# A change to a kernel

A Trainium2 kernel in raw Bass. Each change is traced through the code before it is run; then its result is given, and at the end why.

## The inputs

From the reference program:

~~~python
kernel_name = 'mk_sandwich_d1_jaxref_r4_36db59'
~~~

The reference program's inputs, by name, type and shape:

~~~text
L0_attn_x: float32 [8, 512, 512]
L0_attn_W_dkv: float32 [512, 128]
L0_attn_b_dkv: float32 [128]
L0_attn_W_dq: float32 [512, 128]
L0_attn_b_dq: float32 [128]
L0_attn_W_uk: float32 [128, 0]
L0_attn_b_uk: float32 [0]
L0_attn_W_uv: float32 [128, 512]
L0_attn_b_uv: float32 [512]
L0_attn_W_uq: float32 [128, 0]
L0_attn_b_uq: float32 [0]
L0_attn_W_qr: float32 [128, 512]
L0_attn_b_qr: float32 [512]
L0_attn_W_kr: float32 [512, 512]
L0_attn_b_kr: float32 [512]
L0_attn_W_o: float32 [512, 512]
L0_attn_b_o: float32 [512]
L0_ffn_SU_ug: float32 [512]
L0_ffn_SU_dp: float32 [2048]
L0_ffn_Wscale_ug: float32 [4096]
L0_ffn_Wscale_dp: float32 [512]
L0_ffn_W_up: float32 [2048, 512]
L0_ffn_W_gate: float32 [2048, 512]
L0_ffn_W_down: float32 [512, 2048]
~~~

## The kernel

This version passes the check below. Parts that the changes do not touch are left out, as marked.

~~~python
from contextlib import ExitStack
import numpy as np
import concourse.bass as bass
from concourse import mybir
F32 = mybir.dt.float32
F16 = mybir.dt.float16
U32 = mybir.dt.uint32
ALU = mybir.AluOpType
ACT = mybir.ActivationFunctionType
AX = mybir.AxisListType
RMAX = bass.bass_isa.ReduceOp.max
P = 128
NB, S, D = 8, 512, 512
T = S // P
KT = D // P
NH, DH = 16, 32
HG = P // DH
NG = NH // HG
INTER = 2048
NJ = INTER // P
HALF = 256
STACK = 3 * DH
EPS = 1e-5
PASSES = ((0, 0), (0, 1), (1, 0))
W_TOP = 16.0
D_TOP = 256.0
Q_SHIFT, K_SHIFT = 2.0 ** -17, 2.0 ** -4
V_SHIFT = 2.0 ** -12
MAX_SHIFT = 2.0 ** 15
# ... lines 30 to 36 stand in the diff
        out += [("gate", f), ("up", f)]
        if f >= 2:
            out.append(("down", f - 2))
        if f == NJ + 2:
            out += [("fin", 0, 0), ("fin", 0, 1)]
    return out + [("down", 2 * NJ - 2), ("down", 2 * NJ - 1), ("fin", 1, 0), ("fin", 1, 1)]
FILL = (
    "01010102021101000002",
    "0101001001001001001100010010010010001001001001100",
    "0101001001001001001100010010010010001001001001100",
    "0101001001001001001100010010010010001001001001100",
    "01010010010010010011000101001001001001001001102",
    "01020200002020210",
)
def att_steps():
    start = [("x", 0), ("x", 1), ("xn", 0), ("xn", 1), ("ln1", 0), ("x", 2), ("ln1", 1), ("x", 3), ("xn", 2), ("xn", 3),
             ("ln1", 2), ("ln1", 3), ("c", 1), ("c", 0), ("v", 0), ("v", 1), ("v", 2), ("v", 3), ("proj", 0, 0), ("proj", 0, 1)]
    groups = []
    for g in range(NG):
        out = [("stack", g, w, j) for w in range(2) for j in range(2)]
# ... lines 57 to 73 left out
def weave(plan, ffn, ahead):
# ... lines 75 to 80 left out
    for step in plan:
# ... lines 82 to 84 left out
        elif isinstance(step, int):
# ... lines 86 to 94 left out
BOTH = weave(PLAN, FFN, AHEAD)
HEAD = [(d, s) for d, s in BOTH if d == 0]
REST = [(0, s) for s in FFN[AHEAD:]]
ITEMS = [s for s in ATT if s[0] in ("ln1", "c", "v", "proj", "stack", "smax", "maxrow", "st", "o", "ln2")]
ITEM = {s: n for n, s in enumerate(ITEMS)}
IPB = len(ITEMS) // 2
assert len(ITEMS) % 2 == 0
SCRATCH = [s for s in ATT if s[0] in ("xn", "proj", "norm", "on")]
SCR = {s: n for n, s in enumerate(SCRATCH)}
NS = len(SCRATCH)
NST = NG * 2 * T * 2
NAV = NG * 2 * T
def setup_block(nc, a, ps, ps16, sem, sb, w):
    with ExitStack() as stage:
        def tmp(name, shape, dt=F32):
            return sb(name, shape, dt, stage)
        scale = w["scale"]
        nat = [tmp("nat0", [P, NJ, D]), tmp("nat1", [P, NJ, D])]
        fly = tmp("fly", [P, 2048])
# ... lines 114 to 123 stand in the diff
        ws_up = tmp("ws_up", [P, NJ])
        ws_gate = tmp("ws_gate", [P, NJ])
        ws_dp = tmp("ws_dp", [P, KT])
        prod = tmp("prod", [P, NJ])
        m_own = tmp("m_own", [P, C_N])
        m_all = tmp("m_all", [P, C_N])
        m_bias = tmp("m_bias", [P, 8])
        bound = tmp("bound", [P, C_N])
        inv = tmp("inv", [P, C_N])
        one = tmp("one", [P, 8])
# ... lines 134 to 146 stand in the diff
        s_whi, s_wlo = sem("s_whi"), sem("s_wlo")
# ... lines 148 to 164 stand in the diff
            sp.dma_start(attr[:, A_KR:A_KR + KT, :], a["W_kr"].rearrange("(k p) n -> p k n", p=P)).then_inc(s_attw, 16)
            sp.dma_start(attr[:, A_O:A_O + KT, :], a["W_o"].rearrange("(k p) n -> p k n", p=P)).then_inc(s_attw, 16)
            sp.dma_start(attr[:, A_DQ, :].rearrange("p (k n) -> p k n", k=KT),
                         a["W_dq"].rearrange("(k p) n -> p k n", p=P)).then_inc(s_attw, 16)
            sp.dma_start(attr[:, A_DKV, :].rearrange("p (k n) -> p k n", k=KT),
                         a["W_dkv"].rearrange("(k p) n -> p k n", p=P)).then_inc(s_attw, 16)
            sp.dma_start(attr[:, A_QR, :], a["W_qr"]).then_inc(s_attw, 16)
            sp.dma_start(attr[:, A_UV, :], a["W_uv"]).then_inc(s_attw, 16)
            for m, (name, s) in enumerate((("W_up", s_up), ("W_gate", s_gate))):
                src = a[name].rearrange("(i p) n -> p i n", p=P)
# ... lines 175 to 181 stand in the diff
        def _(pool):
            nc.gpsimd.memset(ident32[:], 0.0).then_inc(s_pool, 1)
            nc.gpsimd.memset(w["ident"][:], 0.0).then_inc(s_pool, 1)
            pool.wait_ge(s_pool, 2)
# ... lines 186 to 212 stand in the diff
                sc.dma_start(dst, a[name].partition_broadcast(P)).then_inc(s_bias, 16)
            small = [(b_uv_col[:], a["b_uv"].rearrange("(k p) -> p k", p=P)),
                     (c_raw[:, 0:1], a["b_dq"].rearrange("(p o) -> p o", o=1)),
                     (c_raw[:, 1:2], a["b_dkv"].rearrange("(p o) -> p o", o=1)),
                     (su_ug[:], a["SU_ug"].rearrange("(k p) -> p k", p=P)),
                     (su_dp[:], a["SU_dp"].rearrange("(k p) -> p k", p=P)),
                     (ws_up[:], a["Wscale_ug"][0:INTER].rearrange("(k p) -> p k", p=P)),
                     (ws_gate[:], a["Wscale_ug"][INTER:2 * INTER].rearrange("(k p) -> p k", p=P)),
                     (ws_dp[:], a["Wscale_dp"].rearrange("(k p) -> p k", p=P)),
                     (w["rope"][:], a["rope"].rearrange("i (t p) d -> p i t d", p=P)),
# ... lines 223 to 231 stand in the diff
                nonlocal hp
                for i in range(n_tiles):
                    sc.wait_ge(s_hp, hp + 1)
# ... lines 235 to 242 stand in the diff
                        if tc >= 4:
# ... lines 244 to 270 stand in the diff
                done += len(stages(m))
                pe.wait_ge(s_add, done)
                pe.wait_ge(s_sub, done)
                for q in range(4):
                    if tr >= 4:
                        pe.wait_ge(s_tc, tr - 3)
                    for i in range(4):
                        blk = (i * 4 + q) if m < 2 else (q * 4 + i)
                        mm = nc.tensor.transpose(ps[:, tr % 4, i * P:(i + 1) * P], natural(m, c)[:, blk * P:(blk + 1) * P],
                                                 ident32[:])
                    mm.then_inc(s_tp, 1)
                    tr += 1
# ... lines 283 to 288 stand in the diff
                                         start=True, stop=True).then_inc(s_hp, 1)
                        hp += 1
# ... lines 291 to 297 stand in the diff
        def _(dve):
            chain = [0]
            def link(ins):
                chain[0] += 1
                ins.then_inc(s_own, 1)
                dve.wait_ge(s_own, chain[0])
            ts, tt_, stt = nc.vector.tensor_scalar, nc.vector.tensor_tensor, nc.vector.scalar_tensor_tensor
            def biggest(out_, in_, ax=AX.X):
                link(nc.vector.tensor_reduce(out_, in_, ax, ALU.max, apply_absolute_value=True))
            link(nc.vector.memset(w["ones"][:], 1.0))
            for pick, rows, value in ((w["pick_q"], (0, 64), ROW_SHIFT), (w["pick_k"], (32, 96), 1.0)):
                link(nc.vector.memset(pick[:], 0.0))
                for r in rows:
                    link(nc.vector.memset(pick[r:r + 1, :], value))
            link(nc.vector.memset(m_own[:], 0.0))
            link(nc.vector.memset(one[:], 1.0))
            dve.wait_ge(s_small, 16 * 10)
            dve.wait_ge(s_bias, 16 * 3)
            for k in range(KT):
                link(ts(b_uv_rep[:, k, :], had[:], 0.0, b_uv_col[:, k:k + 1], ALU.mult, ALU.add))
            nc.vector.memset(one[:], 1.0).then_inc(s_bo, 1)
            link(tt_(prod[:], ws_up[:], ws_gate[:], ALU.mult))
            link(tt_(prod[:], prod[:], su_dp[:], ALU.mult))
            dve.wait_ge(s_attw, 16 * 6)
            for col, lo, n in ((C_KR, A_KR, KT), (C_O, A_O, KT), (C_DQ, A_DQ, 1), (C_DKV, A_DKV, 1), (C_QR, A_QR, 1),
                               (C_UV, A_UV, 1)):
# ... lines 324 to 340 stand in the diff
                link(ts(bound[:, cs], bound[:, cs], 1e-30, None, ALU.max))
                link(ts(bound[:, cs].bitcast(U32), bound[:, cs].bitcast(U32), 0x7F800000, None, ALU.bitwise_and))
                link(nc.vector.reciprocal(inv[:, cs], bound[:, cs]))
# ... lines 344 to 351 stand in the diff
                     op0=ALU.mult, op1=ALU.max))
            scale_of(C_KR, W_TOP)
            link(ts(m_bias[:, 2:3], m_bias[:, 1:2], sc1(C_DQ), 2.0 ** -22, ALU.mult, ALU.mult))
            link(tt_(bound[:, C_QR:C_QR + 1], m_bias[:, 2:3], m_all[:, C_QR:C_QR + 1], ALU.max))
            scale_of(C_QR, W_TOP)
# ... lines 357 to 381 stand in the diff
            bias_rows(w["bias_qk"], b512[:, 0, :], (32, 96), sc1(C_KR), 1.0)
            bias_rows(w["bias_qk"], b512[:, 1, :], (0, 64), m_bias[:, 6:7], 1.0)
            link(ts(m_bias[:, 7:8], m_bias[:, 4:5], sc1(C_O), None, ALU.mult))
            bias_rows(w["bias_o"], bo, (0, 64), m_bias[:, 7:8], 1.0 / ROW_SHIFT)
            link(ts(w["eps_y"][:], m_bias[:, 7:8], m_bias[:, 7:8], EPS, ALU.mult, ALU.mult))
            link(ts(w["exp_scale"][:], bound[:, C_DQ:C_DQ + 1], bound[:, C_QR:C_QR + 1], 1.0 / W_TOP ** 2,
                    ALU.mult, ALU.mult))
# ... lines 389 to 404 stand in the diff
                for i in range(n_tiles):
                    hi, lo = dst(i)
                    dve.wait_ge(s_whi, hp + 1)
                    stt(out=lo, in0=ps[:, 4 + hp % 4, :], scalar=fac(i), in1=hi, op0=ALU.mult,
                        op1=ALU.subtract).then_inc(s_wlo, 1)
                    hp += 1
            def up_low(m, c):
# ... lines 412 to 443 stand in the diff
    with ctx:
        def sb(name, shape, dt, where=ctx):
            return where.enter_context(nc.sbuf_tensor(name, shape, dt))
        def sem(name):
            return ctx.enter_context(nc.semaphore(name))
        ps = ctx.enter_context(nc.psum_tensor("ps", [P, 8, 512], F32))
        ps16 = ps[:].bitcast(F16)
        att_w = sb("att_w", [P, A_N, 2, 512], F16)
        up_w = sb("up_w", [P, KT, 2, INTER], F16)
        gate_w = sb("gate_w", [P, KT, 2, INTER], F16)
        down_w = sb("down_w", [P, NJ, 2, D], F16)
        att_raw = att_w[:].rearrange("p a b n -> p (a b n)").bitcast(F32).rearrange("p (a n) -> p a n", a=A_N)
        down_raw = down_w[:].rearrange("p a b n -> p (a b n)").bitcast(F32).rearrange("p (a n) -> p a n", a=NJ)
        bias_qk = sb("bias_qk", [P, 512], F16)
        bias_o = sb("bias_o", [P, 512], F16)
        pick_q = sb("pick_q", [P, P], F16)
        pick_k = sb("pick_k", [P, P], F16)
        ident = sb("ident", [P, P], F16)
        ones = sb("ones", [P, DH], F16)
        rope = sb("rope", [P, 4, T, DH], F32)
        scale = sb("scale", [P, C_N], F32)
# ... lines 465 to 467 left out
        eps_f = sb("eps_f", [P, 1], F32)
        half_gate = sb("half_gate", [P, NJ], F32)
        mhalf = sb("mhalf", [P, 1], F32)
        setup_block(nc, a, ps, ps16, sem, sb, dict(
            att_w=att_w, up_w=up_w, gate_w=gate_w, down_w=down_w, att_raw=att_raw, down_raw=down_raw,
            bias_qk=bias_qk, bias_o=bias_o, pick_q=pick_q, pick_k=pick_k, ident=ident, ones=ones, rope=rope,
            scale=scale, c_bias=c_bias, exp_scale=exp_scale, eps_y=eps_y, eps_f=eps_f,
            half_gate=half_gate, mhalf=mhalf))
        xt = sb("xt", [P, 2, D], F32)
        scr = sb("scr", [P, 2, D], F32)
        nhl = sb("nhl", [P, 2, D], F16)
        xT = sb("xT", [P, 2, KT, S], F16)
        cT = sb("cT", [P, 2, 2, S], F16)
        tok = sb("tok", [P, 2, T, HG, STACK], F16)
        mtok = sb("mtok", [P, T, HG, DH], F16)
        kT = sb("kT", [P, HG, S], F16)
        qT = sb("qT", [P, HG, S], F16)
        v = sb("v", [P, T, 2, D], F16)
        p32 = sb("p32", [P, 2, 512], F32)
        pr = sb("pr", [P, 2, 2, HG, HALF], F16)
        oT = sb("oT", [P, NG, 2, S], F16)
        x2T = sb("x2T", [P, 2, KT, S], F16)
        act = sb("act", [P, 2, HALF], F32)
        hid = sb("hid", [P, 2, 2, HALF], F16)
        yt = sb("yt", [P, 2, D], F32)
# ... lines 493 to 505 left out
        work = [ps[:, 0, :], ps[:, 1, :]]
        work16 = [ps16[:, 0, :], ps16[:, 1, :]]
        o_acc, den_acc = ps[:, 2, :], ps[:, 3, :]
        ffn_ps = [ps[:, 4, :], ps[:, 5, :]]
        down_ps = [ps[:, 6, :], ps[:, 7, :]]
        credit = {}
        def counted(name, per_batch):
            s = sem(name)
# ... lines 514 to 550 left out
        init_own = sem("init_own")
        primed = sem("primed")
        tok_init = sem("tok_init")
# ... lines 554 to 560 left out
        def run(eng, parts):
            def steps(b, plan):
                for delta, step in plan:
                    if step[0] in parts:
                        parts[step[0]](b + delta, *step[1:])
# ... lines 566 to 570 left out
        def _(sp):
            for s, n in credit.values():
                sp.sem_inc(s, n)
            sp.sem_inc(primed, 1)
# ... lines 575 to 577 left out
            def load_x(b, r):
                k = r % 2
                if r < 2:
                    sp.wait_ge(*of(ln2_norm, T, b - 1, T - 2 + r))
                    sp.wait_ge(*of(y_out[k], 16 * T // 2, b - 1, 16 * T // 2 - 1))
                elif r < T + 2:
                    sp.wait_ge(*of(ln1_norm, T, b, r - 2))
                else:
                    sp.wait_ge(*of(ln2_norm, T, b, r - 2 - T))
                    sp.wait_ge(*of(y_out[k], 16 * T // 2, b, 15))
                sp.dma_start(xt[:, k, :], x_v[b, r % T]).then_inc(x_in[k], 16)
# ... lines 589 to 594 left out
            def oy(b, t):
                sp.wait_ge(*of(y_ready, T, b, t))
                sp.dma_start(y_v[b, t], xt[:, t % 2, :]).then_inc(y_out[t % 2], 16)
# ... lines 598 to 600 left out
            def gate(b, f):
                if f % NJ == 8:
                    for tt in range(2):
                        n = 2 * (f // NJ) + tt
                        sp.wait_ge(*of(y_out[tt], 16 * T // 2, b, 16 * (n // 2) + 15))
                        sp.wait_ge(*of(out_done[tt], 16 * T // 2, b, 16 * (n // 2) - 1))
                        sp.dma_start(yt[:, tt, :], y_v[b, n]).then_inc(y_in[tt], 16)
            def fin(b, hf, tt):
                sp.wait_ge(*of(fin_done, T, b, 2 * hf + tt))
                sp.dma_start(out_v[b, 2 * hf + tt], yt[:, tt, :]).then_inc(out_done[tt], 16)
            run(sp, dict(x=x, proj=proj, oy=oy, on=on, gate=gate, fin=fin))
            for k in range(2):
                sp.wait_ge(*of(out_done[k], 16 * T // 2, NB - 1, 16 * T // 2 - 1))
                sp.wait_ge(*of(y_out[k], 16 * T // 2, NB - 1, 16 * T // 2 - 1))
        @block.tensor
        def _(pe):
            pe.wait_ge(primed, 1)
            pe.wait_ge(tok_init, 3)
            def item(b, step, *after):
                k = bank(step)
                pe.wait_ge(freed[k], (b + 1) * IPB + ITEM[step] // 2)
                other = [ITEM[s] // 2 + 1 for s in after if bank(s) != k]
                if other:
                    pe.wait_ge(freed[1 - k], (b + 1) * IPB + max(other))
                return k
            def transposes(b, step, split):
                k = item(b, step)
                pe.wait_ge(*of(scr_free, NS, b, SCR[split]))
                for part in range(2):
                    for kt in range(KT):
                        col = (part * KT + kt) * P
                        mm = nc.tensor.transpose(work16[k][:, col:col + P], nhl[:, part, kt * P:(kt + 1) * P], ident[:])
                mm.then_inc(filled[k], 1)
# ... lines 634 to 637 left out
            def c(b, w):
                step = ("c", w)
                k = item(b, step, ("ln1", T - 2), ("ln1", T - 1))
                for kt in range(KT):
                    for n, (pw, px) in enumerate(PASSES):
                        mm = nc.tensor.matmul(work[k], att_w[:, A_DQ + w, pw, kt * P:(kt + 1) * P], xT[:, px, kt, :],
                                              start=kt == n == 0, stop=kt == KT - 1 and n == 2)
                mm.then_inc(filled[k], 1)
            def v_(b, t):
                step = ("v", t)
                k = item(b, step, ("c", 1))
                for n, (pc, pw) in enumerate(PASSES):
                    mm = nc.tensor.matmul(work[k], cT[:, 1, pc, t * P:(t + 1) * P], att_w[:, A_UV, pw, :],
                                          start=n == 0, stop=n == 2)
                mm.then_inc(filled[k], 1)
            def proj(b, g, w):
# ... lines 654 to 660 left out
                for t in range(T):
                    for kt in range(KT if w == 0 else 1):
                        for pa, pw in PASSES:
                            lhs = xT[:, pa, kt, t * P:(t + 1) * P] if w == 0 else cT[:, 0, pa, t * P:(t + 1) * P]
                            tile = A_KR + kt if w == 0 else A_QR
                            mm = nc.tensor.matmul(work[k][:, t * P:(t + 1) * P], lhs, att_w[:, tile, pw, cols],
                                                  start=False, stop=True, skip_group_check=True)
                mm.then_inc(filled[k], 1)
            def stack(b, g, w, j):
# ... lines 670 to 672 left out
                for hh in range(2):
                    for t in range(T):
                        col = (hh * T + t) * P
                        mm = nc.tensor.transpose(work16[k][0:STACK, col:col + P], tok[:, w, t, 2 * j + hh, :], ident[:])
                mm.then_inc(filled[k], 1)
# ... lines 678 to 682 left out
            def maxrow(b, g, j):
# ... lines 684 to 686 left out
                for hh in range(2):
                    for t in range(T):
                        col = (hh * T + t) * P
                        mm = nc.tensor.transpose(work16[k][STACK:P, col:col + P], mtok[:, t, 2 * j + hh, :], ident[:])
                mm.then_inc(filled[k], 1)
            def st(b, g, u, j):
# ... lines 693 to 695 left out
                for hh in range(2):
                    mm = nc.tensor.matmul(work[k][:, hh * HALF:(hh + 1) * HALF], kT[:, 2 * j + hh, kt * P:(kt + 1) * P],
                                          qT[:, 2 * j + hh, qh * HALF:(qh + 1) * HALF], start=True, stop=True)
                mm.then_inc(filled[k], 1)
            def av(b, g, u):
# ... lines 701 to 709 left out
                for i, (pv, pp) in enumerate(PASSES):
# ... lines 711 to 715 left out
                for pp in range(2):
                    for h in range(HG):
                        mm = nc.tensor.matmul(den_acc[h * DH:(h + 1) * DH, q], ones[:], pr[:, n % 2, pp, h, :],
                                              start=u == 0 and pp == 0, stop=True, skip_group_check=True)
                mm.then_inc(av_done, 1)
            def o(b, t):
# ... lines 722 to 725 left out
                for g in range(NG):
                    for n, (po, pw) in enumerate(PASSES):
                        mm = nc.tensor.matmul(work[k], oT[:, g, po, t * P:(t + 1) * P], att_w[:, A_O + g, pw, :],
                                              start=False, stop=g == NG - 1 and n == 2)
                mm.then_inc(filled[k], 1)
            def down(b, f):
                hf, j = divmod(f, NJ)
                pe.wait_ge(*of(h_lo, 2 * NJ, b, f))
                for tt in range(2):
                    if j == 0:
                        pe.wait_ge(*of(fin_done, T, b, 2 * hf + tt - 2))
                    for n, (ph, pw) in enumerate(PASSES):
                        mm = nc.tensor.matmul(down_ps[tt], hid[:, f % 2, ph, tt * P:(tt + 1) * P], down_w[:, j, pw, :],
                                              start=j == n == 0, stop=j == NJ - 1 and n == 2)
                mm.then_inc(down_done, 1)
            def product(b, f, half, weights):
                hf, j = divmod(f, NJ)
                for kt in range(KT):
                    for n, (pw, px) in enumerate(PASSES):
                        mm = nc.tensor.matmul(ffn_ps[f % 2][:, half * HALF:(half + 1) * HALF],
                                              weights[:, kt, pw, j * P:(j + 1) * P],
                                              x2T[:, px, kt, hf * HALF:(hf + 1) * HALF],
                                              start=kt == n == 0, stop=kt == KT - 1 and n == 2)
                return mm
            def gate(b, f):
# ... lines 751 to 755 left out
                product(b, f, 0, gate_w)
            def up(b, f):
                product(b, f, 1, up_w).then_inc(f_filled, 1)
            run(pe, dict(ln1=ln1, ln2=ln2, c=c, v=v_, proj=proj, stack=stack, smax=smax, maxrow=maxrow,
                         st=st, av=av, o=o, gate=gate, up=up, down=down))
        @block.scalar
        def _(sc):
            sc.wait_ge(primed, 1)
            sc.wait_ge(tok_init, 3)
            def got(b, step):
                k = bank(step)
                sc.wait_ge(filled[k], fill(b, step))
                return k
            def high(out_, in_, b, step):
                nc.scalar.activation(out_, in_, ACT.Copy).then_inc(part_hi, 1)
# ... lines 771 to 774 left out
            def normed_high(b, t, name, ready):
                sc.wait_ge(*of(ready, T, b, t))
                s, delta = before[name, t]
                sc.wait_ge(filled[bank(s)], fill(b + delta, s))
# ... lines 779 to 787 left out
            def v_(b, t):
                k = got(b, ("v", t))
                sc.wait_ge(*of(av_done, NAV, b - 1, NAV - 1))
                nc.scalar.activation(v[:, t, 0, :], work[k], ACT.Copy, scale=V_SHIFT).then_inc(cv_hi, 1)
            def proj(b, g, w):
                sc.wait_ge(*of(rope_sum, 2 * NG, b, 2 * g + w))
                s, bb = (("stack", g - 1, w, 1), b) if g else (("stack", NG - 1, w, 1), b - 1)
                sc.wait_ge(filled[bank(s)], fill(bb, s))
                dst = tok[:, w].rearrange("p t h (r d) -> p (t h) r d", r=3)
                dst = dst[:, :, 0:3:2, :] if w == 0 else dst[:, :, 0:2, :]
                src = scr[:, 0, :].rearrange("p (n r d) -> p n r d", r=1, d=DH).to_broadcast([P, T * HG, 2, DH])
                nc.scalar.activation(dst, src, ACT.Copy).then_inc(part_hi, 1)
            def stack(b, g, w, j):
                step = ("stack", g, w, j)
                k = got(b, step)
                nc.scalar.activation((kT, qT)[w][0:STACK, 2 * j:2 * j + 2, :].rearrange("p h s -> p (h s)"),
                                     work16[k][0:STACK, :], ACT.Copy).then_inc(freed[k], 1)
            def maxrow(b, g, j):
                step = ("maxrow", g, j)
                k = got(b, step)
                nc.scalar.activation(qT[STACK:P, 2 * j:2 * j + 2, :].rearrange("p h s -> p (h s)"),
                                     work16[k][STACK:P, :], ACT.Copy).then_inc(freed[k], 1)
            def st(b, g, u, j):
# ... lines 811 to 813 left out
                sc.wait_ge(*of(p_lo[j], NAV, b, n // 2 - 1))
                nc.scalar.activation(p32[:, j, :], work[k], ACT.Exp, scale=exp_scale[:, 0:1]).then_inc(freed[k], 1)
            def norm(b, g):
                step = ("norm", g)
                sc.wait_ge(*of(o_freed, NG, b, g))
                s = ("o", T - 1)
                sc.wait_ge(filled[bank(s)], fill(b - 1, s))
                high(oT[:, g, 0, :], scr[:, 0, :], b, step)
            def h_high(b, f):
                sc.wait_ge(*of(f_freed, 2 * NJ, b, f))
                sc.wait_ge(*of(down_done, 2 * NJ, b, f - 2))
                nc.scalar.activation(hid[:, f % 2, 0, :], act[:, f % 2, :], ACT.Copy).then_inc(h_hi, 1)
            def up(b, f):
                sc.wait_ge(*of(f_filled, 2 * NJ, b, f))
                sc.wait_ge(*of(h_lo, 2 * NJ, b, f - 2))
                nc.scalar.activation(act[:, f % 2, :], ffn_ps[f % 2][:, 0:HALF], ACT.Tanh,
                                     scale=half_gate[:, f % NJ:f % NJ + 1]).then_inc(tanh_done, 1)
                if f:
                    h_high(b, f - 1)
            def down(b, f):
# ... lines 834 to 838 left out
        def _(dve):
# ... lines 840 to 855 left out
            def stats(b, kind, n, src, st_, mv_, t, eps):
# ... lines 857 to 861 left out
                nc.vector.tensor_scalar(ve[:, row, t:t + 1], mv_[:, t, 1:2], eps, None, ALU.add).then_inc(done, 1)
# ... lines 863 to 866 left out
            def xn(b, t):
# ... lines 868 to 870 left out
                nc.vector.tensor_scalar(scr[:, k, :], xt[:, k, :], mv1[:, t, 0:1], rs[:, 0, t:t + 1],
                                        ALU.subtract, ALU.mult).then_inc(ln1_norm, 1)
            def ln1(b, t):
                k2 = got(b, ("ln1", t))
                nc.vector.tensor_copy(xT[:, :, :, t * P:(t + 1) * P],
                                      work16[k2].rearrange("p (a k n) -> p a k n", a=2, k=KT)).then_inc(freed[k2], 1)
            def c(b, w):
                k = got(b, ("c", w))
                dve.wait_ge(*of(cv_hi, 2 + T, b, w))
                nc.vector.scalar_tensor_tensor(out=cT[:, w, 1, :], in0=work[k], scalar=c_bias[:, w:w + 1],
                                               in1=cT[:, w, 0, :], op0=ALU.add, op1=ALU.subtract).then_inc(freed[k], 1)
            def v_(b, t):
                k = got(b, ("v", t))
                dve.wait_ge(*of(cv_hi, 2 + T, b, 2 + t))
                nc.vector.scalar_tensor_tensor(out=v[:, t, 1, :], in0=work[k], scalar=V_SHIFT, in1=v[:, t, 0, :],
                                               op0=ALU.mult, op1=ALU.subtract).then_inc(freed[k], 1)
            def proj(b, g, w):
# ... lines 888 to 890 left out
                src = work[k].rearrange("p (t h d) -> p t h d", t=T, h=HG)
# ... lines 892 to 896 left out
            def smax(b, g, h, t):
# ... lines 898 to 900 left out
                if (h, t) == (HG - 1, T - 1):
# ... lines 902 to 905 left out
                    nc.vector.scalar_tensor_tensor(out=mtok[:, :, :, 1], in0=mx[:], scalar=-1.0 / MAX_SHIFT,
                                                   in1=mtok[:, :, :, 0], op0=ALU.mult,
                                                   op1=ALU.subtract).then_inc(neg_max, 1)
            def st(b, g, u, j):
# ... lines 910 to 913 left out
                dst = pr[:, m % 2, :, 2 * j:2 * j + 2, :]
                hi, lo = (dst[:, i].rearrange("p h q -> p (h q)") for i in range(2))
                nc.vector.tensor_copy(hi, p32[:, j, :]).then_inc(p_hi, 1)
                if j == 1:
                    dve.wait_ge(*of(p_hi, NST, b, 2 * m + 1))
                    nc.vector.tensor_tensor(lo, p32[:, j, :], hi, ALU.subtract).then_inc(p_lo[1], 1)
            def norm(b, g):
# ... lines 921 to 923 left out
                nc.vector.tensor_tensor(scr[:, 0, :], o_acc, scr[:, 0, :], ALU.mult).then_inc(o_freed, 1)
# ... lines 925 to 928 left out
            def oy(b, t):
# ... lines 930 to 935 left out
                nc.vector.scalar_tensor_tensor(out=xt[:, kx, :], in0=work[k], scalar=rs[:, 1, t:t + 1],
                                               in1=xt[:, kx, :], op0=ALU.mult, op1=ALU.add).then_inc(freed[k], 1)
                dve.wait_ge(freed[k], fill(b, step))
                nc.vector.tensor_scalar(xt[:, kx, :], xt[:, kx, :], nmr[:, 1, t:t + 1], None,
                                        ALU.add).then_inc(y_ready, 1)
                dve.wait_ge(*of(y_ready, T, b, t))
                stats(b, "y", t, xt[:, kx, :], st3, mv3, t, EPS)
            def on(b, t):
# ... lines 944 to 946 left out
                nc.vector.tensor_scalar(scr[:, kx, :], xt[:, kx, :], mv3[:, t, 0:1], rs[:, 2, t:t + 1],
                                        ALU.subtract, ALU.mult).then_inc(ln2_norm, 1)
            def ln2(b, t):
# ... lines 950 to 952 left out
                nc.vector.tensor_copy(x2T[:, :, :, t * P:(t + 1) * P],
                                      work16[k].rearrange("p (a k n) -> p a k n", a=2, k=KT)).then_inc(freed[k], 1)
            def up(b, f):
# ... lines 956 to 959 left out
                nc.vector.scalar_tensor_tensor(out=act[:, k, :], in0=ffn_ps[k][:, HALF:2 * HALF], scalar=H_SHIFT,
                                               in1=act[:, k, :], op0=ALU.mult, op1=ALU.mult).then_inc(f_freed, 1)
            def fin(b, hf, tt):
# ... lines 963 to 972 left out
                nc.vector.tensor_scalar(yt[:, tt, :], yt[:, tt, :], nmr[:, 3, n:n + 1], None,
                                        ALU.add).then_inc(fin_done, 1)
# ... lines 975 to 977 left out
        def _(pool):
# ... lines 979 to 983 left out
            def low(b, step, out_, in_, hi):
                pool.wait_ge(*of(part_hi, NS, b, SCR[step]))
                nc.gpsimd.tensor_tensor(out_, in_, hi, ALU.subtract).then_inc(scr_free, 1)
# ... lines 987 to 996 left out
            def proj(b, g, w):
# ... lines 998 to 1003 left out
                nc.gpsimd.tensor_tensor(a1[:, :, 1, :], a1[:, :, 1, :], a2[:, :, 0, :], ALU.add).then_inc(rope_sum, 1)
                pool.wait_ge(*of(part_hi, NS, b, SCR[s]))
                dst = tok[:, w].rearrange("p t h (r d) -> p (t h) r d", r=3)
                nc.gpsimd.tensor_tensor(dst[:, :, 1 + w, :], scr[:, 0, :].rearrange("p (n d) -> p n d", d=DH),
                                        dst[:, :, 0, :], ALU.subtract).then_inc(scr_free, 1)
            def st(b, g, u, j):
# ... lines 1010 to 1013 left out
                dst = pr[:, m % 2, :, 0:2, :]
                nc.gpsimd.tensor_tensor(dst[:, 1].rearrange("p h q -> p (h q)"), p32[:, 0, :],
                                        dst[:, 0].rearrange("p h q -> p (h q)"), ALU.subtract).then_inc(p_lo[0], 1)
            def norm(b, g):
                low(b, ("norm", g), oT[:, g, 1, :], scr[:, 0, :], oT[:, g, 0, :])
            def h_low(b, f):
                pool.wait_ge(*of(h_hi, 2 * NJ, b, f))
                nc.gpsimd.tensor_tensor(hid[:, f % 2, 1, :], act[:, f % 2, :], hid[:, f % 2, 0, :],
                                        ALU.subtract).then_inc(h_lo, 1)
# ... lines 1023 to 1025 left out
            def down(b, f):
# ... lines 1027 to 1034 left out
def constants():
# ... lines 1036 to 1040 left out
    had = np.ones((1, 1), np.float32)
    while had.shape[0] < P:
        had = np.block([[had, had], [had, -had]])
# ... lines 1044 to 1058 left out
~~~

## The check

Each version is built for the chip and then run in the instruction-level simulator with its race detector on. The run must end, and the outputs must be finite and agree with the reference within bounds. A version can fail by a data race, a semaphore race, a deadlock, NaN or inf, wrong values, a read of memory that it has not written, or a refusal by the build. The simulator fills memory that was never written with NaN and refuses most reads of bytes that still belong to an earlier tile.

## Change 1, to the kernel above

~~~diff
--- before.py
+++ after.py
@@ -30,7 +30,7 @@
 H_SHIFT = 2.0 ** -14
 ROW_SHIFT = 2.0 ** 12
 A_KR, A_O, A_DQ, A_DKV, A_QR, A_UV, A_N = 0, 4, 8, 9, 10, 11, 12
-(C_DQ, C_DKV, C_QR, C_KR, C_UV, C_O, C_UP, C_GATE, C_DOWN, C_SU, C_PROD, C_N) = range(12)
+(C_DQ, C_DKV, C_QR, C_KR, C_UV, C_O, C_UP, C_GATE, C_DOWN, C_SU, C_PROD, C_CB, C_N) = range(13)
 def ffn_steps():
     out = []
     for f in range(2 * NJ):
@@ -114,10 +114,11 @@
         hadT = tmp("hadT", [P, 2048])
         ident32 = tmp("ident32", [P, P])
         had = tmp("had", [P, P])
-        b512 = hadT[:, 0:1024].rearrange("p (i n) -> p i n", n=512)
-        bo = fly[:, 0:512]
+        room = w["gate_w"][:].rearrange("p a b n -> p (a b n)").bitcast(F32)
+        b512 = room[:, 0:1024].rearrange("p (i n) -> p i n", n=512)
+        bo = room[:, 1024:1536]
         b_uv_col = tmp("b_uv_col", [P, KT])
-        b_uv_rep = fly[:, 512:1024].rearrange("p (k n) -> p k n", k=KT)
+        b_uv_rep = room[:, 1536:2048].rearrange("p (k n) -> p k n", k=KT)
         c_raw = tmp("c_raw", [P, 2])
         su_ug = tmp("su_ug", [P, KT])
         su_dp = tmp("su_dp", [P, NJ])
@@ -134,13 +135,15 @@
         up_f = tmp("up_f", [P, KT])
         gate_f = tmp("gate_f", [P, KT])
         down_f = tmp("down_f", [P, NJ])
-        split32 = hadT[:, 1024:2048].rearrange("p (i n) -> p i n", n=512)
+        split32 = fly[:, 0:1024].rearrange("p (i n) -> p i n", n=512)
+        parts = room[:, 2048:2560]
         s_attw, s_bias, s_small = sem("s_attw"), sem("s_bias"), sem("s_small")
         s_up, s_gate, s_down = sem("s_up"), sem("s_gate"), sem("s_down")
         s_own = sem("s_own")
         s_pool = sem("s_pool")
+        s_upmax = sem("s_upmax")
         s_max, s_maxall = sem("s_max"), sem("s_maxall")
-        s_bo, s_bo_used = sem("s_bo"), sem("s_bo_used")
+        s_bo, s_scales = sem("s_bo"), sem("s_scales")
         s_scaled, s_hi, s_lo = sem("s_scaled"), sem("s_hi"), sem("s_lo")
         s_add, s_sub = sem("s_add"), sem("s_sub")
         s_tp, s_tc, s_hp = sem("s_tp"), sem("s_tc"), sem("s_hp")
@@ -148,17 +151,20 @@
         s_factors = sem("s_factors")
         s_dscaled = sem("s_dscaled")
         attr = w["att_raw"]
+        down = w["down_raw"].rearrange("p a n -> p (a n)")
+        down_t = nat[0]
         CH = 4
         chunks = [(m, c) for m in range(3) for c in range(CH)]
         def natural(m, c):
-            return nat[m % 2][:, 4 * c:4 * c + 4, :].rearrange("p i n -> p (i n)")
+            if m == 2:
+                return down[:, c * INTER:(c + 1) * INTER]
+            return nat[m][:, 4 * c:4 * c + 4, :].rearrange("p i n -> p (i n)")
         def stages(m):
             return [(1, 2), (2, 1)] if m < 2 else [(1, 8), (2, 4), (4, 2), (8, 1)]
         def halves(t, m, h):
             n = 2048 // (2 * h * P)
             r = t.rearrange("p (n r q) -> p n r q", n=n, r=2)
             return r[:, :, 0, :], r[:, :, 1, :]
-        n_tr = 0
         block = stage.enter_context(nc.Block())
         @block.sync
         def _(sp):
@@ -175,7 +181,6 @@
                 for c in range(CH):
                     sp.dma_start(nat[m][:, 4 * c:4 * c + 4, :], src[:, 4 * c:4 * c + 4, :]).then_inc(s, 16)
             src = a["W_down"].rearrange("(o p) n -> p o n", p=P)
-            sp.wait_ge(s_tp, CH * 4)
             for c in range(CH):
                 sp.dma_start(natural(2, c), src[:, c, :]).then_inc(s_down, 16)
         @block.gpsimd
@@ -186,27 +191,40 @@
             for t in (ident32, w["ident"]):
                 nc.gpsimd.affine_select(out=t[:], in_=t[:], compare_op=ALU.not_equal, fill=1.0, base=0,
                                         pattern=[[-1, P]], channel_multiplier=1).then_inc(s_pool, 1)
+            k = 0
+            def differences(m):
+                nonlocal k
+                for c in range(CH):
+                    if m < 2:
+                        pool.wait_ge((s_up, s_gate)[m], 16 * CH)
+                    if k == 0:
+                        pool.wait_ge(s_upmax, 1)
+                    for i, (h, _) in enumerate(stages(m)):
+                        src, dst = (natural(m, c), fly[:]) if i % 2 == 0 else (fly[:], natural(m, c))
+                        if k:
+                            pool.wait_ge(s_add, k)
+                            pool.wait_ge(s_sub, k)
+                        x0, x1 = halves(src, m, h)
+                        nc.gpsimd.tensor_tensor(halves(dst, m, h)[1], x0, x1, ALU.subtract).then_inc(s_sub, 1)
+                        k += 1
+            differences(0)
             pool.wait_ge(s_max, 1)
             nc.gpsimd.partition_all_reduce(m_all[:, 0:C_N], m_own[:, 0:C_N], P, RMAX).then_inc(s_maxall, 1)
-            k = 0
-            for n, (m, c) in enumerate(chunks):
-                if m == 2 and c == 0:
-                    pool.wait_ge(s_max, 2)
-                    nc.gpsimd.partition_all_reduce(m_all[:, C_DOWN:C_DOWN + 1], m_own[:, C_DOWN:C_DOWN + 1], P,
-                                                   RMAX).then_inc(s_maxall, 1)
-                pool.wait_ge((s_up, s_gate, s_dscaled)[m], 16 * CH if m < 2 else c + 1)
-                for i, (h, _) in enumerate(stages(m)):
-                    src, dst = (natural(m, c), fly[:]) if i % 2 == 0 else (fly[:], natural(m, c))
-                    if i:
-                        pool.wait_ge(s_add, k)
-                    elif n:
-                        pool.wait_ge(s_add, k)
-                    if k == 0:
-                        pool.wait_ge(s_bo_used, 1)
-                    x0, x1 = halves(src, m, h)
-                    nc.gpsimd.tensor_tensor(halves(dst, m, h)[1], x0, x1, ALU.subtract).then_inc(s_sub, 1)
-                    k += 1
+            differences(1)
+            pool.wait_ge(s_add, k)
+            pool.wait_ge(s_scales, 1)
+            for n in range(A_N):
+                col = C_KR if n < A_O else C_O if n < A_DQ else {A_DQ: C_DQ, A_DKV: C_DKV, A_QR: C_QR, A_UV: C_UV}[n]
+                if n == 0:
                     pool.wait_ge(s_sub, k)
+                nc.gpsimd.tensor_scalar(split32[:, n % 2, :], attr[:, n, :], scale[:, col:col + 1], None,
+                                        ALU.mult).then_inc(s_scaled, 1)
+                pool.wait_ge(s_scaled, n + 1)
+                pool.wait_ge(s_hi, n + 1)
+                nc.gpsimd.tensor_tensor(w["att_w"][:, n, 1, :], split32[:, n % 2, :], w["att_w"][:, n, 0, :],
+                                        ALU.subtract).then_inc(s_lo, 1)
+            pool.wait_ge(s_lo, A_N)
+            differences(2)
         @block.scalar
         def _(sc):
             for dst, name in ((b512[:, 0, :], "b_kr"), (b512[:, 1, :], "b_qr"), (bo, "b_o")):
@@ -223,9 +241,10 @@
                      (had[:], a["had"])]
             for dst, src in small:
                 sc.dma_start(dst, src, allow_slow_non_contiguous=True).then_inc(s_small, 16)
-            for n in range(A_N):
-                sc.wait_ge(s_scaled, n + 1)
-                nc.scalar.activation(w["att_w"][:, n, 0, :], split32[:, n % 2, :], ACT.Copy).then_inc(s_hi, 1)
+            sc.wait_ge(s_down, 16 * CH)
+            sc.wait_ge(s_small, 16 * 10)
+            for c in range(CH):
+                nc.scalar.activation(natural(2, c), natural(2, c), ACT.Copy, scale=ws_dp[:, c:c + 1]).then_inc(s_dscaled, 1)
             hp = 0
             tc = 0
             def rotated(n_tiles, fac, dst):
@@ -235,8 +254,9 @@
                     nc.scalar.activation(dst(i)[0], ps[:, 4 + hp % 4, :], ACT.Copy, scale=fac(i)).then_inc(s_whi, 1)
                     hp += 1
             sc.wait_ge(s_factors, 1)
-            sc.wait_ge(s_lo, A_N)
             for n, (m, c) in enumerate(chunks):
+                if n == 4:
+                    sc.wait_ge(s_scales, 1)
                 for q in range(4):
                     sc.wait_ge(s_tp, tc + 1)
                     if m < 2:
@@ -244,27 +264,27 @@
                             sc.wait_ge(s_hp, tc - 3)
                         dst = hadT[:, q * 512:(q + 1) * 512]
                     else:
-                        if tc == 32:
-                            sc.wait_ge(s_wlo, 32)
-                        dst = w["down_raw"][:, 4 * q:4 * q + 4, c * P:(c + 1) * P]
+                        dst = down_t[:, 4 * q:4 * q + 4, c * P:(c + 1) * P]
                     src = ps[:, tc % 4, :] if m < 2 else ps[:, tc % 4, :].rearrange("p (i n) -> p i n", i=4)
                     nc.scalar.activation(dst, src, ACT.Copy).then_inc(s_tc, 1)
                     tc += 1
+                    if 3 <= n < 6:
+                        i = (n - 3) * 4 + q
+                        sc.wait_ge(s_scaled, i + 1)
+                        nc.scalar.activation(w["att_w"][:, i, 0, :], split32[:, i % 2, :], ACT.Copy).then_inc(s_hi, 1)
                 if m < 2:
                     wt, f = ((w["up_w"], up_f), (w["gate_w"], gate_f))[m]
                     rotated(4, lambda i: f[:, i:i + 1], lambda i: (wt[:, i, 0, c * 512:(c + 1) * 512],))
-            sc.wait_ge(s_factors, 2)
             rotated(NJ, lambda i: down_f[:, i:i + 1], lambda i: (w["down_w"][:, i, 0, :],))
         @block.tensor
         def _(pe):
             pe.wait_ge(s_attw, 16 * 6)
             pe.wait_ge(s_bo, 1)
             for k in range(KT):
-                mm = nc.tensor.matmul(ps[:, 0, :], b_uv_rep[:, k, :], attr[:, A_O + k, :], start=k == 0, stop=k == KT - 1)
+                mm = nc.tensor.matmul(ps[:, 7, :], b_uv_rep[:, k, :], attr[:, A_O + k, :], start=k == 0, stop=k == KT - 1)
             mm.then_inc(s_bo, 1)
             pe.wait_ge(s_pool, 4)
             pe.wait_ge(s_small, 16 * 10)
-            pe.wait_ge(s_bo_used, 1)
             tr = hp = 0
             done = 0
             for m, c in chunks:
@@ -283,6 +303,8 @@
                 if m < 2:
                     for q in range(4):
                         pe.wait_ge(s_tc, tr - 3 + q)
+                        if hp == 3:
+                            pe.wait_ge(s_scales, 1)
                         if hp >= 4:
                             pe.wait_ge(s_wlo, hp - 3)
                         nc.tensor.matmul(ps[:, 4 + hp % 4, :], had[:], hadT[:, q * 512:(q + 1) * 512],
@@ -291,7 +313,7 @@
             for i in range(NJ):
                 pe.wait_ge(s_tc, 48)
                 pe.wait_ge(s_wlo, hp - 3)
-                nc.tensor.matmul(ps[:, 4 + hp % 4, :], had[:], w["down_raw"][:, i, :],
+                nc.tensor.matmul(ps[:, 4 + hp % 4, :], had[:], down_t[:, i, :],
                                  start=True, stop=True).then_inc(s_hp, 1)
                 hp += 1
         @block.vector
@@ -324,17 +346,29 @@
                 biggest(m_own[:, col:col + 1], attr[:, lo:lo + n, :].rearrange("p k n -> p (k n)"))
             biggest(m_own[:, C_SU:C_SU + 1], su_ug[:])
             biggest(m_own[:, C_PROD:C_PROD + 1], prod[:])
+            biggest(m_own[:, C_CB:C_CB + 1], c_raw[:])
             for i in range(2):
                 biggest(m_bias[:, i:i + 1], b512[:, i, :])
+            k = 0
+            def sums(m, c):
+                nonlocal k
+                for i, (h, _) in enumerate(stages(m)):
+                    src, dst = (natural(m, c), fly[:]) if i % 2 == 0 else (fly[:], natural(m, c))
+                    dve.wait_ge(s_sub, k)
+                    dve.wait_ge(s_add, k)
+                    x0, x1 = halves(src, m, h)
+                    tt_(halves(dst, m, h)[0], x0, x1, ALU.add).then_inc(s_add, 1)
+                    k += 1
             dve.wait_ge(s_up, 16 * CH)
             biggest(m_own[:, C_UP:C_UP + 1], nat[0][:].rearrange("p i n -> p (i n)"))
-            biggest(m_own[:, C_DOWN:C_DOWN + 1], c_raw[:])
+            nc.vector.memset(one[:], 1.0).then_inc(s_upmax, 1)
+            for c in range(CH):
+                sums(0, c)
             dve.wait_ge(s_gate, 16 * CH)
-            chain[0] += 1
-            nc.vector.tensor_reduce(m_own[:, C_GATE:C_GATE + 1], nat[1][:].rearrange("p i n -> p (i n)"), AX.X, ALU.max,
-                                    apply_absolute_value=True).then_inc(s_own, 1)
-            dve.wait_ge(s_own, chain[0])
-            nc.vector.tensor_copy(bound[:, 0:1], one[:, 0:1]).then_inc(s_max, 1)
+            biggest(m_own[:, C_GATE:C_GATE + 1], nat[1][:].rearrange("p i n -> p (i n)"))
+            dve.wait_ge(s_dscaled, CH)
+            biggest(m_own[:, C_DOWN:C_DOWN + 1], down)
+            nc.vector.memset(one[:], 1.0).then_inc(s_max, 1)
             dve.wait_ge(s_maxall, 1)
             def scale_of(col, top):
                 cs = slice(col, col + 1)
@@ -344,8 +378,17 @@
                 link(ts(scale[:, cs], inv[:, cs], top, None, ALU.mult))
             def sc1(col):
                 return scale[:, col:col + 1]
+            for col, other in ((C_UP, C_SU), (C_GATE, C_SU), (C_DOWN, C_PROD)):
+                link(tt_(bound[:, col:col + 1], m_all[:, col:col + 1], m_all[:, other:other + 1], ALU.mult))
+                scale_of(col, D_TOP if col == C_DOWN else W_TOP)
+            for f, src, col, n in ((up_f, su_ug, C_UP, D), (gate_f, su_ug, C_GATE, D), (down_f, prod, C_DOWN, INTER)):
+                link(ts(f[:], src[:], sc1(col), float(n) ** -0.5, ALU.mult, ALU.mult))
+            nc.vector.memset(one[:], 1.0).then_inc(s_factors, 1)
+            link(ts(m_bias[:, 2:3], sc1(C_UP), sc1(C_GATE), sc1(C_DOWN), ALU.mult, ALU.mult))
+            link(ts(m_bias[:, 2:3], m_bias[:, 2:3], 2.0 * H_SHIFT, None, ALU.mult))
+            link(ts(w["eps_f"][:], m_bias[:, 2:3], m_bias[:, 2:3], EPS, ALU.mult, ALU.mult))
             for col in (C_DQ, C_DKV):
-                link(stt(out=bound[:, col:col + 1], in0=m_all[:, C_DOWN:C_DOWN + 1], scalar=1.0 / D,
+                link(stt(out=bound[:, col:col + 1], in0=m_all[:, C_CB:C_CB + 1], scalar=1.0 / D,
                          in1=m_all[:, col:col + 1], op0=ALU.mult, op1=ALU.max))
                 scale_of(col, W_TOP)
             link(stt(out=bound[:, C_KR:C_KR + 1], in0=m_bias[:, 0:1], scalar=1.0 / D, in1=m_all[:, C_KR:C_KR + 1],
@@ -357,25 +400,19 @@
             link(nc.vector.tensor_copy(bound[:, C_UV:C_UV + 1], m_all[:, C_UV:C_UV + 1]))
             scale_of(C_UV, W_TOP)
             dve.wait_ge(s_bo, 2)
-            link(tt_(bo, bo, ps[:, 0, :], ALU.add))
+            link(tt_(bo, bo, ps[:, 7, :], ALU.add))
             biggest(m_bias[:, 3:4], bo)
             link(ts(m_bias[:, 4:5], sc1(C_DKV), sc1(C_UV), V_SHIFT, ALU.mult, ALU.mult))
             link(ts(m_bias[:, 5:6], m_bias[:, 3:4], m_bias[:, 4:5], 2.0 ** -22, ALU.mult, ALU.mult))
             link(tt_(bound[:, C_O:C_O + 1], m_bias[:, 5:6], m_all[:, C_O:C_O + 1], ALU.max))
             scale_of(C_O, W_TOP)
-            for col in (C_UP, C_GATE):
-                link(tt_(bound[:, col:col + 1], m_all[:, col:col + 1], m_all[:, C_SU:C_SU + 1], ALU.mult))
-                scale_of(col, W_TOP)
-            for f, col in ((up_f, C_UP), (gate_f, C_GATE)):
-                link(ts(f[:], su_ug[:], sc1(col), float(D) ** -0.5, ALU.mult, ALU.mult))
-            nc.vector.memset(one[:], 1.0).then_inc(s_factors, 1)
             link(tt_(w["c_bias"][:], c_raw[:], scale[:, C_DQ:C_DKV + 1], ALU.mult))
             def bias_rows(dst, src, rows, factor1, factor2):
                 link(ts(src, src, factor1, factor2, ALU.mult, ALU.mult))
-                link(nc.vector.tensor_copy(split32[:, 0, 0:256].bitcast(F16), src))
-                link(tt_(split32[:, 0, 256:512].bitcast(F16), src, split32[:, 0, 0:256].bitcast(F16), ALU.subtract))
+                link(nc.vector.tensor_copy(parts[:, 0:256].bitcast(F16), src))
+                link(tt_(parts[:, 256:512].bitcast(F16), src, parts[:, 0:256].bitcast(F16), ALU.subtract))
                 for r, half in zip(rows, range(2)):
-                    link(nc.vector.tensor_copy(dst[r:r + 1, :], split32[r:r + 1, 0, 256 * half:256 * half + 256].bitcast(F16)))
+                    link(nc.vector.tensor_copy(dst[r:r + 1, :], parts[r:r + 1, 256 * half:256 * half + 256].bitcast(F16)))
             link(nc.vector.memset(w["bias_qk"][:], 0.0))
             link(nc.vector.memset(w["bias_o"][:], 0.0))
             link(ts(m_bias[:, 6:7], sc1(C_DQ), sc1(C_QR), 1.0 / ROW_SHIFT, ALU.mult, ALU.mult))
@@ -389,16 +426,7 @@
             link(ts(w["exp_scale"][:], w["exp_scale"][:], bound[:, C_KR:C_KR + 1],
                     1.0 / (W_TOP * Q_SHIFT * K_SHIFT * DH ** 0.5), ALU.mult, ALU.mult))
             link(ts(w["half_gate"][:], ws_gate[:], bound[:, C_GATE:C_GATE + 1], 0.5 / W_TOP, ALU.mult, ALU.mult))
-            nc.vector.memset(one[:], 1.0).then_inc(s_bo_used, 1)
-            hi_n = 0
-            for n in range(A_N):
-                col = C_KR if n < A_O else C_O if n < A_DQ else {A_DQ: C_DQ, A_DKV: C_DKV, A_QR: C_QR, A_UV: C_UV}[n]
-                ts(split32[:, n % 2, :], attr[:, n, :], sc1(col), None, ALU.mult).then_inc(s_scaled, 1)
-                dve.wait_ge(s_scaled, n + 1)
-                dve.wait_ge(s_hi, n + 1)
-                nc.vector.tensor_tensor(w["att_w"][:, n, 1, :], split32[:, n % 2, :], w["att_w"][:, n, 0, :],
-                                        ALU.subtract).then_inc(s_lo, 1)
-            k = 0
+            nc.vector.memset(one[:], 1.0).then_inc(s_scales, 1)
             hp = 0
             def rotated_low(n_tiles, fac, dst):
                 nonlocal hp
@@ -412,32 +440,19 @@
                 wt, f = ((w["up_w"], up_f), (w["gate_w"], gate_f))[m]
                 cols = slice(c * 512, (c + 1) * 512)
                 rotated_low(4, lambda i: f[:, i:i + 1], lambda i: (wt[:, i, 0, cols], wt[:, i, 1, cols]))
-            for n, (m, c) in enumerate(chunks):
-                if m == 2 and c == 0:
-                    dve.wait_ge(s_down, 16 * CH)
-                    for cc in range(CH):
-                        link(ts(natural(2, cc), natural(2, cc), ws_dp[:, cc:cc + 1], None, ALU.mult))
-                    biggest(m_own[:, C_DOWN:C_DOWN + 1], nat[0][:].rearrange("p i n -> p (i n)"))
-                    nc.vector.memset(one[:], 1.0).then_inc(s_max, 1)
-                    dve.wait_ge(s_maxall, 2)
-                    link(tt_(bound[:, C_DOWN:C_DOWN + 1], m_all[:, C_DOWN:C_DOWN + 1], m_all[:, C_PROD:C_PROD + 1],
-                             ALU.mult))
-                    scale_of(C_DOWN, D_TOP)
-                    link(ts(down_f[:], prod[:], sc1(C_DOWN), float(INTER) ** -0.5, ALU.mult, ALU.mult))
-                    link(ts(m_bias[:, 2:3], sc1(C_UP), sc1(C_GATE), sc1(C_DOWN), ALU.mult, ALU.mult))
-                    link(ts(m_bias[:, 2:3], m_bias[:, 2:3], 2.0 * H_SHIFT, None, ALU.mult))
-                    link(ts(w["eps_f"][:], m_bias[:, 2:3], m_bias[:, 2:3], EPS, ALU.mult, ALU.mult))
-                    nc.vector.memset(one[:], 1.0).then_inc(s_factors, 1)
-                    nc.vector.memset(m_bias[:], 1.0).then_inc(s_dscaled, CH)
-                for i, (h, _) in enumerate(stages(m)):
-                    src, dst = (natural(m, c), fly[:]) if i % 2 == 0 else (fly[:], natural(m, c))
-                    dve.wait_ge(s_sub, k)
-                    dve.wait_ge(s_add, k)
-                    x0, x1 = halves(src, m, h)
-                    tt_(halves(dst, m, h)[0], x0, x1, ALU.add).then_inc(s_add, 1)
-                    k += 1
-                if 1 <= n and chunks[n - 1][0] < 2:
-                    up_low(*chunks[n - 1])
+            for c in range(2):
+                sums(1, c)
+                up_low(0, c)
+            sums(1, 2)
+            sums(1, 3)
+            up_low(0, 2)
+            up_low(0, 3)
+            up_low(1, 0)
+            dve.wait_ge(s_lo, A_N)
+            for c in range(CH):
+                sums(2, c)
+                if c < 3:
+                    up_low(1, c + 1)
             rotated_low(NJ, lambda i: down_f[:, i:i + 1], lambda i: (w["down_w"][:, i, 0, :], w["down_w"][:, i, 1, :]))
 def program(nc, a, out, y_dram):
     ctx = ExitStack()
~~~

### Trace

1. The diff, in order.
   - Constants: adds C_CB, so C_N is 13.
   - Views: b512, bo, b_uv_rep and parts become fp32 columns 0-2559 of `gate_w`. split32 moves from hadT to fly[:, 0:1024].
   - Semaphores: s_upmax and s_scales are new, s_bo_used goes.
   - natural(2, c) becomes down_raw bytes, and transposed down goes to nat[0] (`down_t`).
   - Sync: the s_tp wait before the W_down loads goes.
   - GpSimd: differences(m), one all-reduce, and the att_w scale and low parts.
   - ScalarE: scales W_down and makes the att high parts at n = 3..5.
   - TensorE: the bias product moves to bank 7, with an s_scales wait at hp == 3.
   - VectorE: sums are split out, all factors come early, the tail is reordered.

2. New storage for W_down. Does the unguarded load overwrite anything? `down[:, c * INTER:(c + 1) * INTER]` covers 0-2047, 2048-4095, up to 8191 of 16*512 = 8192 columns. No earlier printed instruction uses down_w. ScalarE waits s_down 64 and s_small 160, scales four chunks in place with ws_dp[:, c], and raises s_dscaled to 4. VectorE waits for 4 before its maximum. GpSimd reads the chunks only after s_max 1, which follows that wait. Each reader has a path.

3. Is the all-reduce input complete? m_own is zeroed. C_CB gets c_raw after s_small 160, while C_UP, C_GATE and C_DOWN are linked before the memset that raises s_max. m_all is 13 wide and read after s_maxall 1. C_DQ and C_DKV now read C_CB instead of the temporarily borrowed C_DOWN, so their value is unchanged. bound and scale for UP, GATE and DOWN are ready before the three factors and eps_f. m_bias column 2 is consumed for eps_f through links before C_QR reuses it.

4. Up phase, k = 0..7. GpSimd waits s_up 64 and s_upmax 1 and writes the second halves of fly; VectorE writes the first halves. For k = 1 GpSimd waits s_add 1 and s_sub 1, VectorE the same, and both write nat[0] chunk 0. Could GpSimd overwrite nat[0] during VectorE's maximum? That maximum is linked before s_upmax. At k = 2 both again wait for 2 before reusing fly. GpSimd's wait on its own s_sub also covers the Trainium skill's warning (GPSIMD Engine Reference) that consecutive Pool instructions are no barrier between cores.

5. Gate phase, k = 8..15. GpSimd may write fly at k = 8 after s_max and both counts at 8. Its first nat[1] write, k = 9, needs s_add 9, which comes from sums(1, 0), after the gate maximum and s_scales. No overlap there.

6. split32 in fly. GpSimd waits s_add 16, s_scales 1 and s_sub 16, so the last readers of fly have finished. For n = 0 it scales attr[:, 0, :] into slot 0, waits s_scaled 1 and s_hi 1, then writes the low part. The raw tile and att_w[:, n] share 2048 bytes; the raw data was copied out before ScalarE writes the high part. Slot 0 is rewritten at n = 2, after s_hi 1 and 2; the n = 0 low read is earlier on the same engine, and GpSimd's own wait for s_scaled 2 at n = 1, raised by an instruction after that read, covers it. GpSimd and VectorE both wait s_lo 12 before chunk (2, 0) touches fly. TensorE's early read of attr A_O precedes s_bo 2, hence s_scales. The `scale` pointer is linked before s_scales, and all these operands are in SBUF, so GpSimd is not asked to touch PSUM.

7. The room in gate_w. Who overwrites it first? ScalarE's gate high write at n = 4, behind `if n == 4: sc.wait_ge(s_scales, 1)`. VectorE's bias_rows are linked before it, and b_uv_rep was consumed by s_bo 2. The DMAs into it are waited through s_bias 48. VectorE's own gate lows follow in program order after s_whi.

8. Bank 7. The bias product is written, s_bo reaches 2, and VectorE reads it for bo. Transposes use banks 0-3 and hp = 0..2 use banks 4-6. hp == 3 waits s_scales before touching bank 7. The old s_bo_used wait guarded bank 0, which no longer holds the product.

9. Can the head of the kernel deadlock? ScalarE scales W_down before waiting s_factors. VectorE finishes sums(0) needing only GpSimd, then gate data, s_dscaled, s_maxall; s_bo 2 needs only TensorE's beginning. TensorE stopped at hp == 3 holds nothing that VectorE needs for s_scales. It proceeds.

10. The middle. VectorE runs sums(1,0), up_low(0,0), sums(1,1), up_low(0,1), sums(1,2), sums(1,3). up_low(0,1) needs s_whi 8, from ScalarE n = 1, which has no att work. Then s_add is 16 without ScalarE n = 3. At n = 3, q = 0, tc = 12: the hadT wait is s_hp 9; TensorE's hp = 8 needs s_wlo 5, met. ScalarE waits s_scaled 1, which GpSimd can give. TensorE hp = 12 needs s_wlo 9, from up_low(0,2), whose s_whi 9-12 come from n = 2. n = 3's rotated gives 13-16 for up_low(0,3). n = 4 raises s_hi to 8 and rotates 17-20 for up_low(1,0).

11. The tail. VectorE waits s_lo 12 after up_low(1,0), s_wlo = 20. ScalarE n = 5 transposes need s_hp 17-20; hp index 19 needs s_wlo 16. Its att items 8-11 finish before its rotated part, so s_lo 12 arrives. TensorE hp = 20..23 need s_wlo 17..20, met. sums(2,0) then raises s_add to 20, and up_low(1,1) takes 21-24. Chunks n = 6 and 7 follow with up_low(1,2) and (1,3). TensorE at n = 8 waits s_add and s_sub for 20, at n = 11 for 32; VectorE and GpSimd reach 32 without later TensorE work. Down hp = 32 waits s_wlo 29, and the last, hp = 47, waits 44.

12. down_t over nat[0]. ScalarE's first write is at tc = 32 after s_tp 33. The Trainium skill (TensorE: Matmul & The Clock Gate) says matmuls complete in program order, so the up transposes that read nat[0] are done, and those waited for VectorE and GpSimd. The product reads down_t only after s_tc 48. down_w high parts overwrite natural(2) only after s_hp 33, behind all 48 groups of transposes; the low parts follow s_whi.

13. Semaphores: s_scaled, s_lo and s_sub rise only on GpSimd, s_hi and s_dscaled only on ScalarE, s_scales once on VectorE. s_bo's second increment follows a wait for the first. Growth in space is a few 4-byte columns.

14. No fault remains. The riskiest access is the new split32 over fly beside gate and down stages, closed by s_add/s_sub 16 before and s_lo 12 after. The interleaving at n = 3..5 also progresses. The forecast is a pass; hidden lines and the Pool operand with a pointer scalar leave a small doubt.

Verdict before the run: it passes the check (chance of passing: 86 in 100).

### Result

The version passed the check.

## Why change 1 passed

A near version deadlocked:

~~~text
DeadlockException: Deadlock detected!
simulate(): machine quiescent with 21 timeline(s) still parked — deadlock:
  core 0 I-1208: parked on SemWait { wait: SyncWait { sync_type: semaphore, id: 121, ant_name: Some("s_whi"), wait_mode: sem_ge_imm, wait_value: Some(9), wait_reg: None }, receive_overhead_ns: 7 }
  core 0 I-1354: parked on SemWait { wait: SyncWait { sync_type: semaphore, id: 97, ant_name: Some("barrier_Pool_Activation_PE_DVE_SP_release"), wait_mode: sem_ge_imm, wait_value: Some(1), wait_reg: None }, receive_overhead_ns: 0 }
[cut]
~~~

From that version to this one:

~~~diff
--- before.py
+++ after.py
@@ -256,8 +256,4 @@
             sc.wait_ge(s_factors, 1)
             for n, (m, c) in enumerate(chunks):
-                if n == 2:
-                    for i in range(A_N):
-                        sc.wait_ge(s_scaled, i + 1)
-                        nc.scalar.activation(w["att_w"][:, i, 0, :], split32[:, i % 2, :], ACT.Copy).then_inc(s_hi, 1)
                 if n == 4:
                     sc.wait_ge(s_scales, 1)
@@ -273,4 +269,8 @@
                     nc.scalar.activation(dst, src, ACT.Copy).then_inc(s_tc, 1)
                     tc += 1
+                    if 3 <= n < 6:
+                        i = (n - 3) * 4 + q
+                        sc.wait_ge(s_scaled, i + 1)
+                        nc.scalar.activation(w["att_w"][:, i, 0, :], split32[:, i % 2, :], ACT.Copy).then_inc(s_hi, 1)
                 if m < 2:
                     wt, f = ((w["up_w"], up_f), (w["gate_w"], gate_f))[m]
@@ -441,10 +441,17 @@
                 cols = slice(c * 512, (c + 1) * 512)
                 rotated_low(4, lambda i: f[:, i:i + 1], lambda i: (wt[:, i, 0, cols], wt[:, i, 1, cols]))
-            for m in range(2):
-                for c in range(CH):
-                    if m == 1 and c == 0:
-                        dve.wait_ge(s_lo, A_N)
-                    sums(m + 1, c)
-                    up_low(m, c)
+            for c in range(2):
+                sums(1, c)
+                up_low(0, c)
+            sums(1, 2)
+            sums(1, 3)
+            up_low(0, 2)
+            up_low(0, 3)
+            up_low(1, 0)
+            dve.wait_ge(s_lo, A_N)
+            for c in range(CH):
+                sums(2, c)
+                if c < 3:
+                    up_low(1, c + 1)
             rotated_low(NJ, lambda i: down_f[:, i:i + 1], lambda i: (w["down_w"][:, i, 0, :], w["down_w"][:, i, 1, :]))
 def program(nc, a, out, y_dram):
~~~

The weakest place is the three-engine exchange that frees `fly` for `split32`. GpSimd scales the attention weights only after `differences(1)`, where k = 15 waits `s_add` 15, and after `pool.wait_ge(s_add, k)` with k = 16. Only VectorE's `sums(1, 3)` raises `s_add` from 14 to 16.

In this version `sums(1, 2)` and `sums(1, 3)` precede `up_low(0, 2)`. ScalarE also has no attention work before `if 3 <= n < 6:`, so its n = 2 rotation supplies `s_whi` 9 to 12.

The near version had neither. At n = 2 ScalarE began with `sc.wait_ge(s_scaled, i + 1)`, ahead of that rotation. VectorE ran `sums(m + 1, c)` then `up_low(m, c)`, so `up_low(0, 2)` came before `sums(1, 3)`. VectorE waited for `s_whi` 9, GpSimd for `s_add` 15, and ScalarE for `s_scaled` 1.

The message prints the `s_whi` wait with value 9. The other two waits follow from the code, since the list is cut. The deciding rule is from the code: each engine's stream reaches an increment only after the waits before it. The code suggests that either move alone would open this cycle (not run).

The trace in hindsight. The forecast was right. Step 10 decided it: it puts `sums(1,3)` before `up_low(0,2)`, has `s_add` reach 16 without ScalarE n = 3, and takes `s_whi` 9-12 from n = 2. Step 11 carries the order to `s_lo` 12, `s_wlo` 20 and the down product, and those counts hold on a recount. One detail is false, without effect on the verdict: steps 1 and 3 give `C_N` as 13 and `m_all` as 13 wide. `C_N` is the last name unpacked from `range(13)`, so it is 12, and `m_all` has 12 columns, which still hold `C_CB` at index 11. The other steps hold. Step 14 ranks the `fly` overlap as the riskiest access, while the near run points to the order of waits, which the trace also closed. The pass settles its doubt about the simulator's handling of the Pool operand with a pointer scalar; it says nothing about the chip. No deciding step rested on left-out lines.

To carry over. When work moves to another engine and reuses a buffer, list for each engine the increments that stand behind its new waits, and check with semaphore values that the engine which must free the buffer is not itself waiting on one of them.
